# A change to a kernel

A Trainium2 kernel in raw Bass. Each change is traced through the code before it is run; then its result is given, and at the end why.

## The inputs

From the reference program:

~~~python
kernel_name = 'mk_adj_resnorm_d4_adj_r2_2b3fbe'
~~~

The reference program's inputs, by name, type and shape:

~~~text
x: float32 [2048, 128]
adj: float32 [2048, 2048]
L0_gnn_gat_W: float32 [3, 128, 128]
L0_gnn_gat_a: float32 [3, 256, 1]
L0_gnn_edge_Wih: float32 [384, 128]
L0_gnn_edge_Whh: float32 [384, 128]
L0_gnn_edge_bih: float32 [384]
L0_gnn_edge_bhh: float32 [384]
L0_gnn_node_Wih: float32 [384, 128]
L0_gnn_node_Whh: float32 [384, 128]
L0_gnn_node_bih: float32 [384]
L0_gnn_node_bhh: float32 [384]
L1_gnn_neigh_W: float32 [128, 128]
L1_gnn_lin_W: float32 [128, 256]
L2_gnn_weight: float32 [128, 128]
L2_gnn_a_l: float32 [128]
L2_gnn_a_r: float32 [128]
L2_gnn_b: float32 [128]
L3_gnn_gcn_w: float32 [128, 128]
L3_gnn_gcn_b: float32 [128]
L3_gnn_ln_g: float32 [128]
L3_gnn_ln_b: float32 [128]
L3_gnn_w_in: float32 [128, 512]
L3_gnn_conv_w: float32 [256, 4]
L3_gnn_conv_b: float32 [256]
L3_gnn_w_xp: float32 [256, 40]
L3_gnn_w_dt: float32 [8, 256]
L3_gnn_b_dt: float32 [256]
L3_gnn_A_log: float32 [256, 16]
L3_gnn_D_skip: float32 [256]
L3_gnn_w_out: float32 [256, 128]
~~~

## The kernel

This version passes the check below. Parts that the changes do not touch are left out, as marked.

~~~python
from contextlib import ExitStack
import numpy as np
import concourse.bass as bass
from concourse import mybir
ALU = mybir.AluOpType
ACT = mybir.ActivationFunctionType
AXL = mybir.AxisListType
F32 = mybir.dt.float32
BF16 = mybir.dt.bfloat16
I32 = mybir.dt.int32
P = 128
N = 2048
NT = N // P
CH = 512
NCH = N // CH
HEADS = 3
ROWS = 1 + 2 * 3 * HEADS
MASKED = 9.0e15
DI = 2
STATES = 16
DTR = 8
TAPS = 4
PAD = 4
HW0 = 0
EBP0 = HW0 + HEADS * N
EBM0 = EBP0 + HEADS * N
W0 = EBM0 + HEADS * N
A20 = W0 + 6 * N
B20 = A20 + 4 * N
QT0 = B20 + 4 * N // 2
BIGW = QT0 + 4 * CH
ATG0 = EBP0
PM0 = ATG0 + 2 * NT * CH
X0 = NT * N
XT0 = X0 + N
A10 = XT0 + N
SC0 = XT0 + N
assert PM0 + NT * CH <= X0 and A10 + 4 * N <= BIGW and SC0 + 4 * N <= BIGW
def gnn_program(nc, t, out):
    ctx = ExitStack()
    with ctx:
        ctx.enter_context(nc.allow_non_contiguous_dma(reason="small weight vectors, laid out once"))
        def sb(name, shape, dt=F32):
            return ctx.enter_context(nc.sbuf_tensor(name, shape, dt))
        def sem(name):
            return ctx.enter_context(nc.semaphore(name))
        big = sb("big", [P, BIGW])
        PS = ctx.enter_context(nc.psum_tensor("PS", [P, 8, CH], F32))
        at_dram = nc.dram_tensor("at_dram", (N, N), F32, kind="Internal").ap()
        e_dram = nc.dram_tensor("e_dram", (6, N), F32, kind="Internal").ap()
        b_dram = nc.dram_tensor("b_dram", (NCH, STATES, CH), F32, kind="Internal").ap()
        ns = sb("ns", [P, N])
# ... lines 53 to 66 left out
        dgt = sb("dgt", [P, P])
# ... lines 68 to 74 left out
        rstd = sb("rstd", [P, NT])
        cst = sb("cst", [P, 2])
        bj = sb("bj", [P, NT])
        dj = sb("dj", [P, NT])
        ci = sb("ci", [P, NT])
        zi = sb("zi", [P, NT])
        w_xp = sb("w_xp", [P, DI, 40])
        neg = sb("neg", [96, 96], BF16)
        sel = sb("sel", [96, STATES, P], BF16)
        conv_b = sb("conv_b", [P, DI])
        dskip = sb("dskip", [P, DI])
        ln_g = sb("ln_g", [P, 1])
        ln_b = sb("ln_b", [P, 1])
        spare = smask[:].rearrange("p s t c -> p (s t c)").bitcast(F32)
        na = spare[:, 0:DI * STATES].rearrange("p (b n) -> p b n", b=DI)
        state = spare[:, DI * STATES:2 * DI * STATES].rearrange("p (n b) -> p n b", b=DI)
        def region(at, words):
            return big[:, at:at + words]
        X = region(X0, N).rearrange("p (t f) -> p t f", f=P)
        XT = region(XT0, N)
        AT = region(0, NT * N).rearrange("p (t i) -> p t i", i=N)
        SC = region(SC0, 4 * N)
# ... lines 97 to 117 left out
        dch = sem("dch")
# ... lines 119 to 134 left out
        st_mm = sem("st_mm")
        var_ready, std_ready, x_ready = sem("var_ready"), sem("std_ready"), sem("x_ready")
        out_sem = sem("out_sem")
        b2_in = sem("b2_in")
        l1_a, l1_add, l1_aev, l1_b = sem("l1_a"), sem("l1_add"), sem("l1_aev"), sem("l1_b")
        l1_h, l1_hev, l1_mm = sem("l1_h"), sem("l1_hev"), sem("l1_mm")
        l2_aev, l2_b, l2_mm, l2_rb, l2_rbev = sem("l2_aev"), sem("l2_b"), sem("l2_mm"), sem("l2_rb"), sem("l2_rbev")
        l2_v, l2_vec, l2_x, l2_xev = sem("l2_v"), sem("l2_vec"), sem("l2_x"), sem("l2_xev")
        gru_step = sem("gru_step")
        ones_ready, walb_ready, x_plus_b = sem("ones_ready"), sem("walb_ready"), sem("x_plus_b")
        q2_act, q2_added, q2_ready, q2_used = sem("q2_act"), sem("q2_added"), sem("q2_ready"), sem("q2_used")
        rest_added, sums_read, z_mm = sem("rest_added"), sem("sums_read"), sem("z_mm")
        w2_in, w3_in, w4_in, cw_in = sem("w2_in"), sem("w3_in"), sem("w4_in"), sem("cw_in")
        sel_ready, neg_ready, xps_ready, dg_ready, wconv_ready = (sem("sel_ready"), sem("neg_ready"), sem("xps_ready"),
                                                                  sem("dg_ready"), sem("wconv_ready"))
        ones_in_dbc, na_exp, na_ready = sem("ones_in_dbc"), sem("na_exp"), sem("na_ready")
        a_mm, a_ev, g_mm, g_ev, h_ready, ht_mm, ht_ev = (sem("a_mm"), sem("a_ev"), sem("g_mm"), sem("g_ev"), sem("h_ready"),
                                                         sem("ht_mm"), sem("ht_ev"))
# ... lines 153 to 161 left out
        skip_mm, y_mm, y_done, yg_ready, o_mm, o_added = (sem("skip_mm"), sem("y_mm"), sem("y_done"), sem("yg_ready"),
                                                          sem("o_mm"), sem("o_added"))
        block = ctx.enter_context(nc.Block())
        def transpose_into(bank, col, src):
            return nc.tensor.transpose(PS[:, bank, col:col + P], src, ident[:])
        H1, AHT = SC[:, 0:N], SC[:, N:2 * N]
        q2 = [SC[:, N * k:N * (k + 1)] for k in range(4)]
        gate_r, gate_z, gru_t, gru_n = ([SC[:, CH * (2 * k + g):CH * (2 * k + g + 1)] for g in range(2)] for k in range(4))
        gru_s = SC[:, 8 * CH:9 * CH]
        walb, b2b = wt[:, 0, :], wt[:, 1, :]
        gcn_w, w_in = wt[:, 2, :], wt[:, 3:7, :]
        w_out, gcn_b, ones_row = wt[:, 7:9, :], wt[0:1, 9, :], wt[0:1, 10, :]
        def strip(c, j, n=1):
            return AT[:, j:j + n, c * CH:(c + 1) * CH]
# ... lines 176 to 192 left out
        STEPS = STATES * NCH
        POOLS = (1, 4, 6)
        def on_pool(k):
            return k % 8 in POOLS and k < STEPS - 3
        def pool_before(k):
            return sum(on_pool(i) for i in range(k))
        def dve_before(k):
            return k - pool_before(k)
        xtiles = X.rearrange("p t f -> p (t f)")
        SPLIT = 1536
        def act_copy(o, i, **kw):
            return nc.scalar.activation(o, i, ACT.Copy, **kw)
        def later_loads(sp):
            sp.dma_start(dgt[:], t["L2_gnn_weight"]).then_inc(w2_in, 16)
            sp.wait_ge(gru_out, 10)
            sp.dma_start(b2b, t["L2_gnn_b"].partition_broadcast(P)).then_inc(b2_in, 16)
            sp.dma_start(gcn_w, t["L3_gnn_gcn_w"]).then_inc(w3_in, 16)
            sp.dma_start(w_in, t["L3_gnn_w_in"].rearrange("k (b m) -> k b m", m=P)).then_inc(w3_in, 16)
            sp.dma_start(w_out, t["L3_gnn_w_out"].rearrange("(b d) m -> d b m", d=P)).then_inc(w3_in, 16)
            sp.dma_start(gcn_b, t["L3_gnn_gcn_b"].rearrange("(o f) -> o f", o=1)).then_inc(w3_in, 16)
            sp.dma_start(ln_g[:], t["L3_gnn_ln_g"].rearrange("(f o) -> f o", o=1)).then_inc(w3_in, 16)
            sp.dma_start(ln_b[:], t["L3_gnn_ln_b"].rearrange("(f o) -> f o", o=1)).then_inc(w3_in, 16)
            sp.dma_start(na, t["L3_gnn_A_log"].rearrange("(b d) k -> d b k", d=P)).then_inc(w3_in, 16)
            for name, v in (("conv_b", conv_b), ("D_skip", dskip)):
                sp.dma_start(v[:], t["L3_gnn_" + name].rearrange("(b d) -> d b", d=P)).then_inc(w3_in, 16)
            sp.dma_start(w_xp[:], t["L3_gnn_w_xp"].rearrange("(b d) k -> d b k", d=P)).then_inc(w4_in, 16)
            sp.wait_ge(x_ready, 8)
            sp.dma_start(w_dt[96:96 + DTR, :], t["L3_gnn_w_dt"]).then_inc(w4_in, 16)
            sp.dma_start(w_dt[96 + DTR:97 + DTR, :], t["L3_gnn_b_dt"].rearrange("(o f) -> o f", o=1)).then_inc(w4_in, 16)
            sp.wait_ge(x_ready, 12)
            sp.dma_start(cwb, t["L3_gnn_conv_w"].partition_broadcast(P)).then_inc(cw_in, 16)
            out_tiles = out.rearrange("(t p) f -> p t f", p=P)
            def store(c):
                sp.wait_ge(x_ready, 12 + c + 1 if c < NCH - 1 else 12 + NCH + 1)
                sp.dma_start(out_tiles[:, 4 * c:4 * c + 4, :], xo[c]).then_inc(out_sem, 16)
            for c in range(NCH):
                sp.wait_ge(dbc_ev, c + 1)
                sp.dma_start(b_dram[c], dbc[0:STATES, :]).then_inc(b_out, 16)
                sp.wait_ge(b_out, 16 * (c + 1))
                for r in range(4):
                    group = 4 * c + r
                    if group >= 2:
                        sp.wait_ge(dbu_ready, 4 * group - 4)
                    sp.dma_start(bb[group % 2], b_dram[c, 4 * r:4 * r + 4, :].partition_broadcast(P)).then_inc(b_in[group % 2], 16)
                    if r == 2 and c:
                        store(c - 1)
            store(NCH - 1)
            sp.wait_ge(out_sem, 64)
        def later_pool(pool):
            nc.gpsimd.memset(sel[:], 0.0).then_inc(sel_ready, 1)
            nc.gpsimd.memset(neg[:], 0.0).then_inc(neg_ready, 1)
            for p in range(3):
                pool.wait_ge(sel_ready, p + 1)
                nc.gpsimd.affine_select(out=sel[:], in_=sel[:], compare_op=ALU.not_equal, fill=1.0,
                                        base=-(32 * p + STATES), pattern=[[-1, STATES], [0, P]],
                                        channel_multiplier=1).then_inc(sel_ready, 1)
            pool.wait_ge(neg_ready, 1)
            nc.gpsimd.affine_select(out=neg[:, 32:96], in_=neg[:, 32:96], compare_op=ALU.not_equal, fill=-1.0, base=-32,
                                    pattern=[[-1, 64]], channel_multiplier=1).then_inc(neg_ready, 1)
            pool.wait_ge(b2_in, 16)
            pool.wait_ge(xt_ev, 12)
            nc.gpsimd.tensor_tensor(X, X, b2b.unsqueeze(1).to_broadcast([P, NT, P]), ALU.add).then_inc(x_plus_b, 1)
            pool.wait_ge(l2_x, 4)
            pool.wait_ge(l2_v, 1)
            for jt in range(1, NT):
                pool.wait_ge(q2_ready, jt + 1)
                if jt > 1:
                    pool.wait_ge(q2_added, jt - 1)
                nc.gpsimd.tensor_tensor(XT[:, 0:SPLIT], (q2[0] if jt == 1 else XT)[:, 0:SPLIT], q2[jt % 4][:, 0:SPLIT],
                                        ALU.add).then_inc(q2_added, 1)
            pool.wait_ge(w3_in, 16 * 9)
            pool.wait_ge(cw_in, 16)
            taps = cwb.rearrange("p d k -> p k d")
            nc.gpsimd.tensor_tensor(wconv, taps, w_in[:, 0:2, :].rearrange("p b m -> p (b m)").unsqueeze(1)
                                    .to_broadcast([P, TAPS, DI * P]), ALU.mult).then_inc(wconv_ready, 1)
            def make_du(c):
                pool.wait_ge(dt_ready, 2 * c + 2)
                pool.wait_ge(u_ready, 2 * c + 2)
                if c >= 2:
                    pool.wait_ge(dbu_ready, STATES * (c - 1))
                nc.gpsimd.tensor_tensor(du[c % 2], dt_[c % 2], u, ALU.mult).then_inc(du_ready, 1)
            def make_dbu(k):
                c, n = k // STATES, k % STATES
                group = k // 4
                if n == 0:
                    pool.wait_ge(du_ready, c + 1)
                if k % 4 == 0:
                    pool.wait_ge(b_in[group % 2], 16 * (group // 2 + 1))
                if k == 2:
                    pool.wait_ge(wconv_ready, 1)
                if k >= 3:
                    pool.wait_ge(scan_done, 2 * (k - 2))
                nc.gpsimd.tensor_tensor(dbu[k % 3], du[c % 2], bb[group % 2][:, k % 4, :].unsqueeze(1).to_broadcast([P, DI, CH]),
                                        ALU.mult).then_inc(dbu_ready, 1)
            def weigh(k):
                pool.wait_ge(scan_done, 2 * (k + 1))
                pool.wait_ge(cc_ready, pool_before(k + 1))
                if pool_before(k):
                    before = max(i for i in range(k) if on_pool(i))
                    pool.wait_ge(y_mm, before + 1)
                nc.gpsimd.tensor_tensor(hcp, cc.unsqueeze(1).to_broadcast([P, DI, CH]), hs[k % 3],
                                        ALU.mult).then_inc(hcp_ready, 1)
            make_du(0)
            for k in range(3):
# ... lines 297 to 304 left out
        def later_act(act):
            def root(k, q):
                act.wait_ge(var_ready, 4 * k + q + 1)
                nc.scalar.activation(rstd[:, 4 * q:4 * q + 4], mv[:, 4 * q:4 * q + 4, 1], ACT.Sqrt,
                                     bias=cst[:, 0:1]).then_inc(std_ready, 1)
            def xt_copy(r, q, bank):
                act.wait_ge(xt_mm, 4 * r + q + 1)
                act_copy(XT[:, q * CH:(q + 1) * CH], PS[:, bank, :]).then_inc(xt_ev, 1)
            def evac(mm, count, dst, q, bank, done):
                act.wait_ge(mm, count)
                act_copy(dst[:, q * CH:(q + 1) * CH], PS[:, bank, :]).then_inc(done, 1)
# ... lines 316 to 338 left out
            def right_factor(q):
                act.wait_ge(l2_rb, q + 1)
                nc.scalar.activation(es[:, q * CH:(q + 1) * CH], PS[:, (5 + q) if q < 3 else 0, :], ACT.Exp,
                                     scale=0.8).then_inc(l2_rbev, 1)
            root(1, 0)
            for q in range(3):
# ... lines 345 to 350 left out
            right_factor(3)
            act.wait_ge(l2_v, 1)
            for dst, src, sc in ((bj, 1, 1.0), (dj, 1, 0.2), (ci, 0, 0.2)):
                nc.scalar.activation(dst[:], PS[:, 4, 0:2 * NT].rearrange("p (t s) -> p t s", s=2)[:, :, src], ACT.Exp,
# ... lines 355 to 357 left out
            act.wait_ge(w3_in, 16 * 9)
            nc.scalar.activation(na, na, ACT.Exp).then_inc(na_exp, 1)
            act.wait_ge(na_exp, 1)
            act_copy(na, na, scale=-1.0).then_inc(na_ready, 1)
            act.wait_ge(l2_vec, 4)
            act.wait_ge(l2_rbev, 4)
            evac(l2_x, 1, ns, 0, 5, l2_xev)
            for jt in range(1, NT, 2):
                if jt >= 4:
                    act.wait_ge(q2_used, jt - 3)
                    act.wait_ge(q2_added, jt - 4)
                    act.wait_ge(rest_added, jt - 4)
                q = q2[jt % 4]
                nc.scalar.activation(q, es[:], ACT.Relu, scale=bj[:, jt:jt + 1], bias=deg[:, jt:jt + 1]).then_inc(q2_act, 1)
                act.wait_ge(q2_act, jt)
                nc.scalar.activation(q, q, ACT.Identity, bias=dj[:, jt:jt + 1]).then_inc(q2_act, 1)
                if jt == 1:
                    for b in range(1, 4):
                        evac(l2_x, b + 1, ns, b, 5 + b % 3, l2_xev)
            act.wait_ge(q2_added, NT - 4)
            act.wait_ge(rest_added, NT - 4)
            for q in range(4):
                evac(l2_mm, q + 1, q2[0], q, q, l2_aev)
            for q in range(4):
                root(2, q)
            def a_copy(c, bank):
                act.wait_ge(a_mm, c + 1)
                if c:
                    act.wait_ge(ht_mm, c)
                act_copy(ahg, PS[:, bank, :]).then_inc(a_ev, 1)
            def relu(c, bank):
                act.wait_ge(g_mm, c + 1)
                nc.scalar.activation(ahg, PS[:, bank, :], ACT.Relu).then_inc(g_ev, 1)
            def inverse_root(ready, count, first, tiles, step, done):
                act.wait_ge(ready, count)
                cols = slice(first, first + tiles)
                nc.scalar.activation(rstd[:, cols], mv[:, cols, 1], ACT.Ln, bias=cst[:, 0:1]).then_inc(step, 1)
                act.wait_ge(step, count)
                nc.scalar.activation(rstd[:, cols], rstd[:, cols], ACT.Exp, scale=-0.5).then_inc(done, 1)
            def ht_copy(c, bank):
                act.wait_ge(ht_mm, c + 1)
                nc.scalar.activation(hT[:, c * CH:(c + 1) * CH], PS[:, bank, :], ACT.Identity, scale=ln_g[:],
                                     bias=ln_b[:]).then_inc(ht_ev, 1)
            def u_out(c, b, bank):
                act.wait_ge(conv_mm, 2 * c + b + 1)
                if c:
                    act.wait_ge(du_ready, c)
                    act.wait_ge(skip_mm, c)
                nc.scalar.activation(u[:, b, :], PS[:, bank, :], ACT.Silu, bias=conv_b[:, b:b + 1]).then_inc(u_ready, 1)
            def z_out(c, b, bank):
                act.wait_ge(zp_mm, 2 * c + b + 1)
                if c >= 2:
                    act.wait_ge(o_mm, c - 1)
                nc.scalar.activation(zg[c % 2][:, b, :], PS[:, bank, :], ACT.Silu).then_inc(zg_ready, 1)
            def dbc_copy(c, bank):
                act.wait_ge(dbc_mm, c + 1)
                act.wait_ge(ones_in_dbc, 1)
                if c:
                    act.wait_ge(b_out, 16 * c)
                    act.wait_ge(dt_mm, 2 * c)
                act_copy(dbc[0:104, :], PS[0:104, bank, :]).then_inc(dbc_ev, 1)
            def piece(c, p, bank):
                if p:
                    act.wait_ge(sub_mm, 2 * c + p)
                elif c >= 2:
                    act.wait_ge(c_mm, STATES * (c - 1))
                act_copy(pieces[c % 2][0:96, :], PS[0:96, bank, :]).then_inc(piece_ev, 1)
            def dt_abs(c, b, bank):
                act.wait_ge(dt_mm, 2 * c + b + 1)
                if c >= 2:
                    act.wait_ge(du_ready, c - 1)
                nc.scalar.activation(dt_[c % 2][:, b, :], PS[:, bank, :], ACT.Abs).then_inc(sp_abs, 1)
            def dt_log(c, b):
                act.wait_ge(sp_abs, 2 * c + b + 1)
                v = dt_[c % 2][:, b, :]
                nc.scalar.activation(v, v, ACT.Exp, scale=-1.0).then_inc(sp_exp, 1)
                act.wait_ge(sp_exp, 2 * c + b + 1)
                nc.scalar.activation(v, v, ACT.Ln, bias=1.0).then_inc(sp_ln, 1)
            def exp_and_log():
                nc.scalar.preload_act_table_set("natural_log_exp_and_others")
            def decay(j):
                k, b = j // 2, j % 2
                c, n = k // STATES, k % STATES
                if n == 0:
                    act.wait_ge(dt_ready, 2 * c + b + 1)
                if j >= 3:
                    act.wait_ge(scan_done, j - 2)
                nc.scalar.activation(PS[:, 5 + j % 3, :], dt_[c % 2][:, b, :], ACT.Exp,
                                     scale=na[:, b, n:n + 1]).then_inc(da_ready, 1)
            def c_copy(k):
                act.wait_ge(c_mm, k + 1)
                act.wait_ge(hcp_ready, pool_before(k))
                act_copy(cc, PS[:, 4, :]).then_inc(cc_ready, 1)
            def save_state(k):
                act.wait_ge(scan_done, 2 * (k + 1))
                act_copy(state[:, k % STATES, :], hs[k % 3][:, :, CH - 1]).then_inc(state_saved, 1)
# ... lines 454 to 518 left out
        def later_pe(pe):
            def xt_fill(r, q, bank, src):
                for b in range(4):
                    m = transpose_into(bank, b * P, src[:, 4 * q + b, :])
                m.then_inc(xt_mm, 1)
            def adjacency_product(weights, q, done):
                pe.wait_ge(diag_back, q + 1)
                for jt in range(4 * q, 4 * q + 4):
                    for c in range(NCH):
                        m = nc.tensor.matmul(PS[:, c, :], weights[:, jt, :], AT[:, jt, c * CH:(c + 1) * CH],
                                             start=(jt == 0), stop=(jt == NT - 1))
                        if jt == NT - 1:
                            m.then_inc(done, 1)
            def tiles_product(q, bank, left, right, done):
                for jt in range(4 * q, 4 * q + 4):
                    m = nc.tensor.matmul(PS[:, bank, jt % 4 * P:(jt % 4 + 1) * P], left[:, jt * P:(jt + 1) * P], right,
                                         start=True, stop=True)
                m.then_inc(done, 1)
# ... lines 537 to 541 left out
            with pe.Fori(0, NCH) as c:
                for g in range(2):
# ... lines 544 to 550 left out
                    nc.tensor.matmul(PS[:, 4 * g + 2, :], wt[:, wi + 2, :], xs, start=True, stop=True)
                    nc.tensor.matmul(PS[:, 4 * g + 3, :], wt[:, wh + 2, :], hx, start=True, stop=True).then_inc(gru_mm, 1)
            pe.wait_ge(gru_out, 2 + 8)
            nst = ns[:].rearrange("p (t i) -> p t i", i=P)
# ... lines 555 to 559 left out
            def x_transpose(q):
                pe.wait_ge(x_ready, q + 1)
                xt_fill(1, q, 4 + q, X)
            def features(q):
                pe.wait_ge(xt_ev, 4 + q + 1)
                tiles_product(q, 4 + q, XT, wt[:, 12, :], l1_h)
# ... lines 566 to 585 left out
            for q in range(4):
                pe.wait_ge(x_ready, 4 + q + 1)
                xt_fill(2, q, q, X)
                pe.wait_ge(xt_ev, 8 + q + 1)
                nc.tensor.matmul(PS[:, (5 + q) if q < 3 else 0, :], walb, XT[:, q * CH:(q + 1) * CH], start=True,
                                 stop=True).then_inc(l2_rb, 1)
                for jt in range(4 * q, 4 * q + 4):
                    m = nc.tensor.matmul(PS[:, 4, 2 * jt:2 * jt + 2], XT[:, jt * P:(jt + 1) * P], war[:], start=True,
                                         stop=True)
                if q == 3:
                    m.then_inc(l2_v, 1)
            def values(q):
                if q < 3:
                    pe.wait_ge(l2_rbev, q + 1)
                else:
                    pe.wait_ge(l2_xev, 1)
                tiles_product(q, 5 + q % 3, XT, dgt[:], l2_x)
            values(0)
            pe.wait_ge(l2_vec, 3)
            pe.wait_ge(l2_rbev, 4)
            pe.wait_ge(l2_xev, 1)
            x2 = ns[:].rearrange("p (t f) -> p t f", f=P)
            for jt in range(NT):
                pe.wait_ge(q2_ready, jt + 1)
                pe.wait_ge(l2_xev, jt // 4 + 1)
                for c in range(NCH):
                    m = nc.tensor.matmul(PS[:, c, :], x2[:, jt, :], q2[jt % 4][:, c * CH:(c + 1) * CH], start=(jt == 0),
                                         stop=(jt == NT - 1))
                    if jt == NT - 1:
                        m.then_inc(l2_mm, 1)
                if jt < NT - 1:
                    m.then_inc(q2_used, 1)
                if jt == 0:
                    for q in range(1, 4):
                        values(q)
            pe.wait_ge(q2_added, NT - 1)
            pe.wait_ge(rest_added, NT - 1)
            for it in range(NT):
                m = nc.tensor.matmul(PS[:, 4, it:it + 1], XT[:, it * P:(it + 1) * P], cst[:, 1:2], start=True, stop=True)
            m.then_inc(z_mm, 1)
            nt = q2[0].rearrange("p (t i) -> p t i", i=P)
            for q in range(4):
                pe.wait_ge(l2_aev, q + 1)
                if q == 3:
                    pe.wait_ge(sums_read, 1)
                for b in range(4):
                    m = transpose_into(4 + (q + 1) % 4, b * P, nt[:, 4 * q + b, :])
                m.then_inc(l2_b, 1)
            def a_part(c, bank, first, last):
                for jt in range(first, last):
                    m = nc.tensor.matmul(PS[:, bank, :], X[:, jt, :], AT[:, jt, c * CH:(c + 1) * CH], start=(jt == 0),
                                         stop=(jt == NT - 1))
                if last == NT:
                    m.then_inc(a_mm, 1)
            def gcn(c, bank):
                pe.wait_ge(a_ev, c + 1)
                nc.tensor.matmul(PS[:, bank, :], ones_row, gcn_b.unsqueeze(1).to_broadcast([1, 4, P]), start=True, stop=False)
                for s in range(4):
                    m = nc.tensor.matmul(PS[:, bank, s * P:(s + 1) * P], ahg[:, s * P:(s + 1) * P], gcn_w, start=False,
                                         stop=(s == 3))
                m.then_inc(g_mm, 1)
            def h_fill(c, bank):
                pe.wait_ge(h_ready, c + 1)
                for s in range(4):
                    m = transpose_into(bank, s * P, ag_tiles[:, s, :])
                m.then_inc(ht_mm, 1)
            def conv_part(c, b, bank, shifts):
                pe.wait_ge(ht_ev, c + 1)
                for s in shifts:
                    skip = s if c == 0 else 0
                    m = nc.tensor.matmul(PS[:, bank, skip:CH], wconv[:, TAPS - 1 - s, b * P:(b + 1) * P],
                                         hT[:, c * CH + skip - s:(c + 1) * CH - s], start=(s == 0), stop=(s == TAPS - 1))
                if shifts[-1] == TAPS - 1:
                    m.then_inc(conv_mm, 1)
            def z_product(c, b, bank):
                nc.tensor.matmul(PS[:, bank, :], w_in[:, 2 + b, :], hT[:, c * CH:(c + 1) * CH], start=True,
                                 stop=True).then_inc(zp_mm, 1)
            def dbc_product(c, bank):
                pe.wait_ge(u_ready, 2 * c + 2)
                for b in range(DI):
                    m = nc.tensor.matmul(PS[0:104, bank, :], xps[:, b, :], u[:, b, :], start=(b == 0), stop=(b == 1))
                m.then_inc(dbc_mm, 1)
            def take_off(c, p, bank):
                pe.wait_ge(piece_ev, 3 * c + p + 1)
                nc.tensor.matmul(PS[0:96, bank, :], neg[64 * p:96, :], pieces[c % 2][64 * p:96, :], start=False, stop=True,
                                 skip_group_check=True).then_inc(sub_mm, 1)
            def dt_product(c, b, bank):
                pe.wait_ge(dbc_ev, c + 1)
                nc.tensor.matmul(PS[:, bank, :], w_dt[96:97 + DTR, b * P:(b + 1) * P], dbc[96:97 + DTR, :], start=True,
                                 stop=True).then_inc(dt_mm, 1)
            def out_product(c, bank, half, done):
                for s in half:
                    for b in range(DI):
                        m = nc.tensor.matmul(PS[:, bank, s * P:(s + 1) * P], zg[c % 2][:, b, s * P:(s + 1) * P], w_out[:, b, :],
                                             start=(b == 0), stop=(b == 1))
                m.then_inc(done, 1)
            def spread(k):
                c = k // STATES
                if k % STATES == 0:
                    pe.wait_ge(piece_ev, 3 * (c + 1))
                if k:
                    if on_pool(k - 1):
                        pe.wait_ge(cc_ready, pool_before(k))
                    else:
                        pe.wait_ge(hcd_ready, dve_before(k))
                nc.tensor.matmul(PS[:, 4, :], sel[:, k % STATES, :], pieces[c % 2][0:96, :], start=True,
                                 stop=True).then_inc(c_mm, 1)
# ... lines 693 to 790 left out
        def later_dve(dve, link):
            def norm(k, v, ready, residual):
                def scale(q):
                    dve.wait_ge(std_ready, 4 * k + q + 1)
                    link(nc.vector.reciprocal(rstd[:, 4 * q:4 * q + 4], rstd[:, 4 * q:4 * q + 4]))
                    for i in range(4 * q, 4 * q + 4):
                        m = nc.vector.tensor_scalar(v[:, i, :], v[:, i, :], mv[:, i, 0:1], rstd[:, i:i + 1],
                                                    ALU.subtract, ALU.mult)
                    m.then_inc(ready, 1)
                for q in range(4):
                    if q == 1:
                        scale(0)
                    residual(q)
                    if q > 1:
                        scale(q - 1)
                    for i in range(4 * q, 4 * q + 4):
                        m = nc.vector.bn_stats(stats[:, i, :], v[:, i, :])
                    link(m)
                    for i in range(4 * q, 4 * q + 4):
                        m = nc.vector.bn_aggr(mv[:, i, :], stats[:, i, :])
                    m.then_inc(var_ready, 1)
                scale(3)
            def add_scaled(q, bank, factors):
                for i in range(4 * q, 4 * q + 4):
                    m = nc.vector.scalar_tensor_tensor(X[:, i, :], PS[:, bank, i % 4 * P:(i % 4 + 1) * P],
                                                       factors[:, i:i + 1], X[:, i, :], ALU.mult, ALU.add)
                link(m)
            def add_bank(q):
                return nc.vector.tensor_tensor(xtiles[:, q * CH:(q + 1) * CH], PS[:, 4 + q, :],
                                               xtiles[:, q * CH:(q + 1) * CH], ALU.add)
# ... lines 821 to 826 left out
            with dve.Fori(0, NCH) as c:
                steps = [0]
                def chain(ins):
                    steps[0] += 1
                    ins.then_inc(gru_step, 1)
                    dve.wait_ge(gru_step, c * 7 + steps[0])
                for g in range(2):
                    dve.wait_ge(gate, c * 2 + g + 1)
                    chain(nc.vector.scalar_tensor_tensor(gru_t[g], PS[:, 4 * g + 3, :], gb[:, 2 * g + 1, 2:3], gate_r[g],
                                                         ALU.add, ALU.mult))
                    nc.vector.tensor_tensor(gru_t[g], PS[:, 4 * g + 2, :], gru_t[g], ALU.add).then_inc(tanh_in, 1)
                    dve.wait_ge(tanh_out, c * 2 + g + 3)
                    chain(nc.vector.tensor_tensor(gru_t[g], XT[:, bass.ds(c * CH, CH)], gru_n[g], ALU.subtract))
                    chain(nc.vector.tensor_tensor(gru_t[g], gru_t[g], gate_z[g], ALU.mult))
                    if g == 0:
                        nc.vector.tensor_tensor(gru_s, gru_t[0], gru_n[0], ALU.add).then_inc(gru_out, 1)
                    else:
                        chain(nc.vector.tensor_tensor(gru_t[1], gru_t[1], gru_n[1], ALU.add))
                        nc.vector.tensor_tensor(ns[:, bass.ds(c * CH, CH)], gru_t[1], gru_s, ALU.add).then_inc(gru_out, 1)
                assert steps[0] == 7
            def diagonal_back(b):
                dve.wait_ge(at_in[b], 16)
                for jt in range(4 * b, 4 * b + 4):
                    blk = AT[:, jt, jt * P:(jt + 1) * P]
                    m = nc.vector.scalar_tensor_tensor(blk, ident[:], dn[:, jt:jt + 1], blk, ALU.mult, ALU.add)
                m.then_inc(diag_back, 1)
            def after_gru(q):
                if q == 2:
                    diagonal_back(0)
                dve.wait_ge(st_mm, q + 1)
                add_scaled(q, 4 + q, dn)
# ... lines 858 to 865 left out
                m.then_inc(l1_add, 1)
            dve.wait_ge(l1_add, 4)
            def after_layer1(q):
                dve.wait_ge(l1_b, q + 1)
                add_scaled(q, q, rdeg)
            norm(1, X, x_ready, after_layer1)
            def add_rest(jt):
                if jt == 1:
                    dve.wait_ge(l2_x, 4)
                    dve.wait_ge(l2_v, 1)
                else:
                    dve.wait_ge(rest_added, jt - 1)
                dve.wait_ge(q2_ready, jt + 1)
                nc.vector.tensor_tensor(XT[:, SPLIT:], (q2[0] if jt == 1 else XT)[:, SPLIT:], q2[jt % 4][:, SPLIT:],
                                        ALU.add).then_inc(rest_added, 1)
            dve.wait_ge(l2_vec, 3)
            dve.wait_ge(l2_rbev, 4)
            for jt in range(NT):
                if jt >= 4:
                    dve.wait_ge(q2_used, jt - 3)
                    dve.wait_ge(q2_added, max(jt - 4, 1))
                if jt % 2 == 0:
                    link(nc.vector.tensor_scalar(q2[jt % 4], es[:], bj[:, jt:jt + 1], dj[:, jt:jt + 1], ALU.mult, ALU.max))
                else:
                    dve.wait_ge(q2_act, jt + 1)
                nc.vector.scalar_tensor_tensor(q2[jt % 4], AT[:, jt, :], 0.0, q2[jt % 4], ALU.not_equal,
                                               ALU.mult).then_inc(q2_ready, 1)
                if jt >= 2:
                    add_rest(jt - 1)
            add_rest(NT - 1)
            dve.wait_ge(z_mm, 1)
            nc.vector.tensor_tensor(zi[:], PS[:, 4, 0:NT], ci[:], ALU.mult).then_inc(sums_read, 1)
            dve.wait_ge(sums_read, 1)
            link(nc.vector.tensor_scalar(zi[:], zi[:], 1e-12, None, ALU.max))
            link(nc.vector.reciprocal(zi[:], zi[:]))
            link(nc.vector.tensor_tensor(zi[:], zi[:], ci[:], ALU.mult))
            dve.wait_ge(x_plus_b, 1)
            def after_layer2(q):
                dve.wait_ge(l2_b, q + 1)
                add_scaled(q, 4 + (q + 1) % 4, zi)
            norm(2, X, x_ready, after_layer2)
            for b in range(DI):
                m = nc.vector.tensor_scalar(dg[:, b, :], ident[:], dskip[:, b:b + 1], None, ALU.mult)
            m.then_inc(dg_ready, 1)
            dve.wait_ge(w4_in, 16 * 3)
            for k in range(3):
                nc.vector.tensor_copy(xps[:, :, 32 * k:32 * (k + 1)], w_xp[:, :, DTR:DTR + 32])
            nc.vector.tensor_copy(xps[:, :, 96:104], w_xp[:, :, 0:DTR]).then_inc(xps_ready, 1)
            dve.wait_ge(a_mm, 1)
            nc.vector.memset(dbc[96:97 + DTR], 1.0).then_inc(ones_in_dbc, 1)
            def spread_of(v, first, count, done):
                for i in range(count):
                    m = nc.vector.bn_stats(stats[:, first + i, :], v[:, i, :])
                link(m)
                for i in range(count):
                    m = nc.vector.bn_aggr(mv[:, first + i, :], stats[:, first + i, :])
                m.then_inc(done, 1)
            def rescale(v, first, count, ready):
                for i in range(count):
                    m = nc.vector.tensor_scalar(v[:, i, :], v[:, i, :], mv[:, first + i, 0:1], rstd[:, first + i:first + i + 1],
                                                ALU.subtract, ALU.mult)
                m.then_inc(ready, 1)
            def h_spread(c):
                dve.wait_ge(g_ev, c + 1)
                spread_of(ag_tiles, 4 * c, 4, h_var)
            def h_rescale(c):
                dve.wait_ge(h_root, c + 1)
                rescale(ag_tiles, 4 * c, 4, h_ready)
            def softplus(c, b, bank):
                dve.wait_ge(sp_ln, 2 * c + b + 1)
                v = dt_[c % 2][:, b, :]
                nc.vector.scalar_tensor_tensor(v, PS[:, bank, :], 0.0, v, ALU.max, ALU.add).then_inc(dt_ready, 1)
            def scan(k):
                c, n = k // STATES, k % STATES
                dve.wait_ge(dbu_ready, k + 1)
                if k >= 3:
                    dve.wait_ge(state_saved, min(k - 2, STEPS - STATES))
                    if on_pool(k - 3):
                        dve.wait_ge(hcp_ready, pool_before(k - 2))
                    else:
                        dve.wait_ge(hcd_ready, dve_before(k - 2))
                if c:
                    dve.wait_ge(state_saved, k - STATES + 1)
                for b in range(DI):
                    j = 2 * k + b
# ... lines 951 to 953 left out
            def weigh(k):
                dve.wait_ge(scan_done, 2 * (k + 1))
                dve.wait_ge(c_mm, k + 1)
                own = dve_before(k)
                if own >= 2:
                    before = [i for i in range(k) if not on_pool(i)][-2]
                    dve.wait_ge(y_mm, before + 1)
                nc.vector.tensor_tensor(hc[own % 2], PS[:, 4, :].unsqueeze(1).to_broadcast([P, DI, CH]), hs[k % 3],
                                        ALU.mult).then_inc(hcd_ready, 1)
            def gated(c, cols, done):
                nc.vector.tensor_tensor(zg[c % 2][:, :, cols], PS[:, 2:4, cols], zg[c % 2][:, :, cols], ALU.mult).then_inc(done, 1)
            def residual(c, bank, first, count, done):
                tile = 4 * c + first
                link(nc.vector.tensor_tensor(xo[c][:, first:first + count, :],
                                             PS[:, bank, first * P:(first + count) * P].rearrange("p (s f) -> p s f", f=P),
                                             X[:, tile:tile + count, :], ALU.add))
# ... lines 970 to 1136 left out
            def softmax(it, k, tiles):
                for j in tiles:
                    s = 2 * (k % 3) + j
                    act.wait_ge(x_done, it * 12 + 2 * k + j + 1)
                    e = nc.scalar.activation(w[s], w[s], ACT.Exp, bias=ymin[:, s:s + 1], scale=-1.0,
                                             accum_out=zsum[:, s:s + 1])
                    if j == 1:
                        e.then_inc(exp_done, 1)
            def evacuate(it, k, parts):
                for v in parts:
                    act.wait_ge(tr2, it * 48 + 8 * k + v + 25)
                    act.wait_ge(qt_used, it * 48 + 8 * k + v + 1)
                    nc.scalar.activation(qt[v % 4], PS[:, v % 4, :], ACT.Copy).then_inc(qt_ready, 1)
            def support(it, pair):
                act.wait_ge(qt_used, it * 48 + 24 * pair + 28)
                act.wait_ge(er_ready, 4)
                nc.scalar.activation(es[:, bass.ds(it * CH + 256 * pair, 256)], PS[:, 4 + pair, 0:256], ACT.Copy,
                                     scale=1.0 / HEADS).then_inc(es_out, 1)
# ... lines 1155 to 1190 left out
            def head_features(k):
                for jt in range(4 * k, 4 * k + 4):
                    b = jt % 4
                    if b < 2:
                        pe.wait_ge(su_act, 3 + (2 * k - 1 + b if k else 0))
                    elif k:
                        pe.wait_ge(su_dve, 4 + 2 * k - 3 + b)
                    nc.tensor.matmul(PS[:, 4 + b, 0:HEADS * P], XT[:, jt * P:(jt + 1) * P],
                                     raw[:, 16:19, :].rearrange("p h f -> p (h f)"), start=True,
                                     stop=True).then_inc(su_mm, 1)
# ... lines 1201 to 1266 left out
                    def fill(v):
                        pe.wait_ge(qt_ready, it * 48 + 8 * k + v + 1)
                        for c in range(2):
                            for j in range(2):
                                m = transpose_into(v % 4, 256 * c + j * P, w[2 * (k % 3) + j][:, (2 * v + c) * P:(2 * v + c + 1) * P])
                        m.then_inc(tr2, 1)
                    def multiply(v):
                        pe.wait_ge(qt_ready, it * 48 + 8 * k + v + 5)
                        if h == 0 and v == 0:
                            pe.wait_ge(es_out, it * 2 + k // 3 + 1)
                        for c in range(2):
                            jt = 2 * v + c
                            m = nc.tensor.matmul(PS[:, 4 + k // 3, 0:256], hw[:, jt, h, :], qt[v % 4][:, 256 * c:256 * c + 256],
                                                 start=(h == 0 and jt == 0), stop=(h == 2 and jt == NT - 1))
                        m.then_inc(qt_used, 1)
# ... lines 1282 to 1291 left out
            def link(ins):
                count[0] += 1
                ins.then_inc(dch, 1)
                dve.wait_ge(dch, count[0])
# ... lines 1296 to 1328 left out
            def rows_out(g):
                dve.wait_ge(ah_done, g + 1)
                nc.vector.tensor_copy(ns[:, g * CH:(g + 1) * CH], PS[:, 4 + g % 2, :]).then_inc(l1_ev, 1)
                dve.wait_ge(e1_done, g + 1)
                dve.wait_ge(deg_done, 4)
                nc.vector.tensor_copy(es[0:ROWS, g * CH:(g + 1) * CH], PS[0:ROWS, 6 + g % 2, :]).then_inc(l1_ev, 1)
# ... lines 1335 to 1375 left out
                def chain(it, ins):
                    steps[0] += 1
                    ins.then_inc(signed_step, 1)
                    dve.wait_ge(signed_step, it * 84 + steps[0])
# ... lines 1380 to 1416 left out
                def weights(it, k, j):
                    pair, h = k // 3, k % 3
                    if j == 0:
                        dve.wait_ge(exp_done, it * 6 + k + 1)
                        nc.vector.reciprocal(rz[:, 2 * h:2 * h + 2], zsum[:, 2 * h:2 * h + 2]).then_inc(rz_done, 1)
                        dve.wait_ge(rz_done, it * 6 + k + 1)
                    s = 2 * h + j
                    m = nc.vector.scalar_tensor_tensor(w[s], w[s], rz[:, s:s + 1], aw[pair][:, j, :], ALU.mult, ALU.mult)
                    if j == 1:
                        m.then_inc(q_done, 1)
                def four_tiles(it, last):
                    for k in range(6):
                        for j in range(2):
                            if k < 5 or not last:
                                logits(it, k + 1, j)
                            weights(it, k, j)
# ... lines 1433 to 1446 left out
_INS = ["x", "adj", "L0_gnn_gat_W", "L0_gnn_gat_a", "L0_gnn_edge_Wih", "L0_gnn_edge_Whh", "L0_gnn_edge_bih",
# ... lines 1448 to 1451 left out
def kernel(**inputs):
# ... lines 1453 to 1458 left out
    for name in _INS:
        a = _np.ascontiguousarray(inputs[name])
        arrays[f"in_{name}"] = a
        aps[name] = nc.dram_tensor(f"in_{name}", a.shape, _mybir.dt.from_np(a.dtype), kind="ExternalInput").ap()
    out = nc.dram_tensor("out_x", (N, P), F32, kind="ExternalOutput").ap()
# ... lines 1464 to 1467 left out
~~~

## The check

Each version is built for the chip and then run in the instruction-level simulator with its race detector on. The run must end, and the outputs must be finite and agree with the reference within bounds. A version can fail by a data race, a semaphore race, a deadlock, NaN or inf, wrong values, a read of memory that it has not written, or a refusal by the build. The simulator fills memory that was never written with NaN and refuses most reads of bytes that still belong to an earlier tile.

## Change 1, to the kernel above

~~~diff
--- before.py
+++ after.py
@@ -28,7 +28,7 @@
 A20 = W0 + 6 * N
 B20 = A20 + 4 * N
 QT0 = B20 + 4 * N // 2
-BIGW = QT0 + 4 * CH
+BIGW = QT0 + 4 * CH + NT
 ATG0 = EBP0
 PM0 = ATG0 + 2 * NT * CH
 X0 = NT * N
@@ -78,7 +78,6 @@
         dj = sb("dj", [P, NT])
         ci = sb("ci", [P, NT])
         zi = sb("zi", [P, NT])
-        w_xp = sb("w_xp", [P, DI, 40])
         neg = sb("neg", [96, 96], BF16)
         sel = sb("sel", [96, STATES, P], BF16)
         conv_b = sb("conv_b", [P, DI])
@@ -87,6 +86,7 @@
         ln_b = sb("ln_b", [P, 1])
         spare = smask[:].rearrange("p s t c -> p (s t c)").bitcast(F32)
         na = spare[:, 0:DI * STATES].rearrange("p (b n) -> p b n", b=DI)
+        w_xp = spare[:, 2 * DI * STATES:2 * DI * STATES + DI * 40].rearrange("p (b k) -> p b k", b=DI)
         state = spare[:, DI * STATES:2 * DI * STATES].rearrange("p (n b) -> p n b", b=DI)
         def region(at, words):
             return big[:, at:at + words]
@@ -138,12 +138,11 @@
         b2_in = sem("b2_in")
         l1_a, l1_add, l1_aev, l1_b = sem("l1_a"), sem("l1_add"), sem("l1_aev"), sem("l1_b")
         l1_h, l1_hev, l1_mm = sem("l1_h"), sem("l1_hev"), sem("l1_mm")
-        l2_aev, l2_b, l2_mm, l2_rb, l2_rbev = sem("l2_aev"), sem("l2_b"), sem("l2_mm"), sem("l2_rb"), sem("l2_rbev")
+        l2_mm, l2_rb, l2_rbev, ones_col = sem("l2_mm"), sem("l2_rb"), sem("l2_rbev"), sem("ones_col")
         l2_v, l2_vec, l2_x, l2_xev = sem("l2_v"), sem("l2_vec"), sem("l2_x"), sem("l2_xev")
         gru_step = sem("gru_step")
         ones_ready, walb_ready, x_plus_b = sem("ones_ready"), sem("walb_ready"), sem("x_plus_b")
-        q2_act, q2_added, q2_ready, q2_used = sem("q2_act"), sem("q2_added"), sem("q2_ready"), sem("q2_used")
-        rest_added, sums_read, z_mm = sem("rest_added"), sem("sums_read"), sem("z_mm")
+        q2_act, q2_ready, q2_used = sem("q2_act"), sem("q2_ready"), sem("q2_used")
         w2_in, w3_in, w4_in, cw_in = sem("w2_in"), sem("w3_in"), sem("w4_in"), sem("cw_in")
         sel_ready, neg_ready, xps_ready, dg_ready, wconv_ready = (sem("sel_ready"), sem("neg_ready"), sem("xps_ready"),
                                                                   sem("dg_ready"), sem("wconv_ready"))
@@ -165,7 +164,10 @@
         def transpose_into(bank, col, src):
             return nc.tensor.transpose(PS[:, bank, col:col + P], src, ident[:])
         H1, AHT = SC[:, 0:N], SC[:, N:2 * N]
-        q2 = [SC[:, N * k:N * (k + 1)] for k in range(4)]
+        q2 = [SC[:, 0:N], SC[:, N:2 * N], SC[:, 2 * N:3 * N], XT]
+        x2 = region(SC0 + 3 * N, NT * (P + 1)).rearrange("p (t f) -> p t f", f=P + 1)
+        def sums(it, cols):
+            return PS[:, it // 3, it % 3 * (P + 1) + cols.start:it % 3 * (P + 1) + cols.stop]
         gate_r, gate_z, gru_t, gru_n = ([SC[:, CH * (2 * k + g):CH * (2 * k + g + 1)] for g in range(2)] for k in range(4))
         gru_s = SC[:, 8 * CH:9 * CH]
         walb, b2b = wt[:, 0, :], wt[:, 1, :]
@@ -199,7 +201,6 @@
         def dve_before(k):
             return k - pool_before(k)
         xtiles = X.rearrange("p t f -> p (t f)")
-        SPLIT = 1536
         def act_copy(o, i, **kw):
             return nc.scalar.activation(o, i, ACT.Copy, **kw)
         def later_loads(sp):
@@ -215,7 +216,7 @@
             sp.dma_start(na, t["L3_gnn_A_log"].rearrange("(b d) k -> d b k", d=P)).then_inc(w3_in, 16)
             for name, v in (("conv_b", conv_b), ("D_skip", dskip)):
                 sp.dma_start(v[:], t["L3_gnn_" + name].rearrange("(b d) -> d b", d=P)).then_inc(w3_in, 16)
-            sp.dma_start(w_xp[:], t["L3_gnn_w_xp"].rearrange("(b d) k -> d b k", d=P)).then_inc(w4_in, 16)
+            sp.dma_start(w_xp, t["L3_gnn_w_xp"].rearrange("(b d) k -> d b k", d=P)).then_inc(w4_in, 16)
             sp.wait_ge(x_ready, 8)
             sp.dma_start(w_dt[96:96 + DTR, :], t["L3_gnn_w_dt"]).then_inc(w4_in, 16)
             sp.dma_start(w_dt[96 + DTR:97 + DTR, :], t["L3_gnn_b_dt"].rearrange("(o f) -> o f", o=1)).then_inc(w4_in, 16)
@@ -249,17 +250,11 @@
             pool.wait_ge(neg_ready, 1)
             nc.gpsimd.affine_select(out=neg[:, 32:96], in_=neg[:, 32:96], compare_op=ALU.not_equal, fill=-1.0, base=-32,
                                     pattern=[[-1, 64]], channel_multiplier=1).then_inc(neg_ready, 1)
+            pool.wait_ge(x_ready, 4)
+            nc.gpsimd.memset(x2[:, :, P], 1.0).then_inc(ones_col, 1)
             pool.wait_ge(b2_in, 16)
             pool.wait_ge(xt_ev, 12)
             nc.gpsimd.tensor_tensor(X, X, b2b.unsqueeze(1).to_broadcast([P, NT, P]), ALU.add).then_inc(x_plus_b, 1)
-            pool.wait_ge(l2_x, 4)
-            pool.wait_ge(l2_v, 1)
-            for jt in range(1, NT):
-                pool.wait_ge(q2_ready, jt + 1)
-                if jt > 1:
-                    pool.wait_ge(q2_added, jt - 1)
-                nc.gpsimd.tensor_tensor(XT[:, 0:SPLIT], (q2[0] if jt == 1 else XT)[:, 0:SPLIT], q2[jt % 4][:, 0:SPLIT],
-                                        ALU.add).then_inc(q2_added, 1)
             pool.wait_ge(w3_in, 16 * 9)
             pool.wait_ge(cw_in, 16)
             taps = cwb.rearrange("p d k -> p k d")
@@ -361,23 +356,21 @@
             act_copy(na, na, scale=-1.0).then_inc(na_ready, 1)
             act.wait_ge(l2_vec, 4)
             act.wait_ge(l2_rbev, 4)
-            evac(l2_x, 1, ns, 0, 5, l2_xev)
+            def value_copy(q):
+                act.wait_ge(l2_x, q + 1)
+                act_copy(x2[:, 4 * q:4 * q + 4, 0:P], PS[:, 6 + q % 2, :].rearrange("p (t f) -> p t f", f=P)).then_inc(l2_xev, 1)
+            value_copy(0)
+            value_copy(1)
             for jt in range(1, NT, 2):
+                if jt == 3:
+                    for q in range(2, 4):
+                        value_copy(q)
                 if jt >= 4:
                     act.wait_ge(q2_used, jt - 3)
-                    act.wait_ge(q2_added, jt - 4)
-                    act.wait_ge(rest_added, jt - 4)
                 q = q2[jt % 4]
                 nc.scalar.activation(q, es[:], ACT.Relu, scale=bj[:, jt:jt + 1], bias=deg[:, jt:jt + 1]).then_inc(q2_act, 1)
                 act.wait_ge(q2_act, jt)
                 nc.scalar.activation(q, q, ACT.Identity, bias=dj[:, jt:jt + 1]).then_inc(q2_act, 1)
-                if jt == 1:
-                    for b in range(1, 4):
-                        evac(l2_x, b + 1, ns, b, 5 + b % 3, l2_xev)
-            act.wait_ge(q2_added, NT - 4)
-            act.wait_ge(rest_added, NT - 4)
-            for q in range(4):
-                evac(l2_mm, q + 1, q2[0], q, q, l2_aev)
             for q in range(4):
                 root(2, q)
             def a_copy(c, bank):
@@ -595,42 +588,29 @@
                 if q == 3:
                     m.then_inc(l2_v, 1)
             def values(q):
-                if q < 3:
-                    pe.wait_ge(l2_rbev, q + 1)
+                if q < 2:
+                    pe.wait_ge(l2_rbev, q + 2)
                 else:
-                    pe.wait_ge(l2_xev, 1)
-                tiles_product(q, 5 + q % 3, XT, dgt[:], l2_x)
+                    pe.wait_ge(l2_xev, q - 1)
+                tiles_product(q, 6 + q % 2, XT, dgt[:], l2_x)
             values(0)
+            values(1)
             pe.wait_ge(l2_vec, 3)
             pe.wait_ge(l2_rbev, 4)
-            pe.wait_ge(l2_xev, 1)
-            x2 = ns[:].rearrange("p (t f) -> p t f", f=P)
+            pe.wait_ge(ones_col, 1)
             for jt in range(NT):
                 pe.wait_ge(q2_ready, jt + 1)
                 pe.wait_ge(l2_xev, jt // 4 + 1)
-                for c in range(NCH):
-                    m = nc.tensor.matmul(PS[:, c, :], x2[:, jt, :], q2[jt % 4][:, c * CH:(c + 1) * CH], start=(jt == 0),
-                                         stop=(jt == NT - 1))
-                    if jt == NT - 1:
+                for it in range(NT):
+                    m = nc.tensor.matmul(sums(it, slice(0, P + 1)), q2[jt % 4][:, it * P:(it + 1) * P], x2[:, jt, :],
+                                         start=(jt == 0), stop=(jt == NT - 1), skip_group_check=True)
+                    if jt == NT - 1 and it % 4 == 3:
                         m.then_inc(l2_mm, 1)
                 if jt < NT - 1:
                     m.then_inc(q2_used, 1)
                 if jt == 0:
-                    for q in range(1, 4):
+                    for q in range(2, 4):
                         values(q)
-            pe.wait_ge(q2_added, NT - 1)
-            pe.wait_ge(rest_added, NT - 1)
-            for it in range(NT):
-                m = nc.tensor.matmul(PS[:, 4, it:it + 1], XT[:, it * P:(it + 1) * P], cst[:, 1:2], start=True, stop=True)
-            m.then_inc(z_mm, 1)
-            nt = q2[0].rearrange("p (t i) -> p t i", i=P)
-            for q in range(4):
-                pe.wait_ge(l2_aev, q + 1)
-                if q == 3:
-                    pe.wait_ge(sums_read, 1)
-                for b in range(4):
-                    m = transpose_into(4 + (q + 1) % 4, b * P, nt[:, 4 * q + b, :])
-                m.then_inc(l2_b, 1)
             def a_part(c, bank, first, last):
                 for jt in range(first, last):
                     m = nc.tensor.matmul(PS[:, bank, :], X[:, jt, :], AT[:, jt, c * CH:(c + 1) * CH], start=(jt == 0),
@@ -869,40 +849,31 @@
                 dve.wait_ge(l1_b, q + 1)
                 add_scaled(q, q, rdeg)
             norm(1, X, x_ready, after_layer1)
-            def add_rest(jt):
-                if jt == 1:
-                    dve.wait_ge(l2_x, 4)
-                    dve.wait_ge(l2_v, 1)
-                else:
-                    dve.wait_ge(rest_added, jt - 1)
-                dve.wait_ge(q2_ready, jt + 1)
-                nc.vector.tensor_tensor(XT[:, SPLIT:], (q2[0] if jt == 1 else XT)[:, SPLIT:], q2[jt % 4][:, SPLIT:],
-                                        ALU.add).then_inc(rest_added, 1)
             dve.wait_ge(l2_vec, 3)
             dve.wait_ge(l2_rbev, 4)
             for jt in range(NT):
                 if jt >= 4:
                     dve.wait_ge(q2_used, jt - 3)
-                    dve.wait_ge(q2_added, max(jt - 4, 1))
                 if jt % 2 == 0:
                     link(nc.vector.tensor_scalar(q2[jt % 4], es[:], bj[:, jt:jt + 1], dj[:, jt:jt + 1], ALU.mult, ALU.max))
                 else:
                     dve.wait_ge(q2_act, jt + 1)
                 nc.vector.scalar_tensor_tensor(q2[jt % 4], AT[:, jt, :], 0.0, q2[jt % 4], ALU.not_equal,
                                                ALU.mult).then_inc(q2_ready, 1)
-                if jt >= 2:
-                    add_rest(jt - 1)
-            add_rest(NT - 1)
-            dve.wait_ge(z_mm, 1)
-            nc.vector.tensor_tensor(zi[:], PS[:, 4, 0:NT], ci[:], ALU.mult).then_inc(sums_read, 1)
-            dve.wait_ge(sums_read, 1)
-            link(nc.vector.tensor_scalar(zi[:], zi[:], 1e-12, None, ALU.max))
-            link(nc.vector.reciprocal(zi[:], zi[:]))
-            link(nc.vector.tensor_tensor(zi[:], zi[:], ci[:], ALU.mult))
             dve.wait_ge(x_plus_b, 1)
             def after_layer2(q):
-                dve.wait_ge(l2_b, q + 1)
-                add_scaled(q, 4 + (q + 1) % 4, zi)
+                dve.wait_ge(l2_mm, q + 1)
+                tiles, cols = range(4 * q, 4 * q + 4), slice(4 * q, 4 * q + 4)
+                for it in tiles:
+                    m = nc.vector.tensor_tensor(zi[:, it:it + 1], sums(it, slice(P, P + 1)), ci[:, it:it + 1], ALU.mult)
+                link(m)
+                link(nc.vector.tensor_scalar(zi[:, cols], zi[:, cols], 1e-12, None, ALU.max))
+                link(nc.vector.reciprocal(zi[:, cols], zi[:, cols]))
+                link(nc.vector.tensor_tensor(zi[:, cols], zi[:, cols], ci[:, cols], ALU.mult))
+                for it in tiles:
+                    m = nc.vector.scalar_tensor_tensor(X[:, it, :], sums(it, slice(0, P)), zi[:, it:it + 1], X[:, it, :],
+                                                       ALU.mult, ALU.add)
+                link(m)
             norm(2, X, x_ready, after_layer2)
             for b in range(DI):
                 m = nc.vector.tensor_scalar(dg[:, b, :], ident[:], dskip[:, b:b + 1], None, ALU.mult)
~~~

### Trace

1. The hunks in order.
   - `BIGW` grows by `NT` = 16 words.
   - `w_xp` moves into `spare` words 64 to 143, and its load loses `[:]`.
   - `l2_aev`, `l2_b`, `q2_added`, `rest_added`, `sums_read` and `z_mm` go; `ones_col` comes.
   - `q2[3]` becomes `XT`. `x2` becomes a 129-column-per-tile view at `SC0 + 3 * N`. `sums(it, cols)` packs three tiles per PSUM bank.
   - `SPLIT` goes. Pool: the adds go, and a memset of `x2[:, :, P]` comes.
   - Act: `value_copy` goes from banks 6/7 to `x2`; the evacuation of banks 0 to 3 goes.
   - PE: `values` uses banks 6/7. The product writes 16 groups of 129 columns, and `l2_mm` is raised at it = 3, 7, 11, 15. The transposes go.
   - DVE: `add_rest` and the `zi` block go; `after_layer2` reads `sums` directly.

2. Space. `QT0` = 21N, so `BIGW` = 22N + 16. `SC0` = 18N, so `x2` starts at 21N and takes 16 * 129 = 2064 = N + 16 words. It ends exactly at `BIGW`. The asserts hold, and net growth is small because `w_xp` (80 words) left.

3. `w_xp` in `spare`: `na` holds 0:32, `state` 32:64 and `w_xp` 64:144, which are disjoint. The load sits behind the same `sp.wait_ge(gru_out, 10)` as the load of `na`. The shape of `smask` and its other readers are left out, so its width is not checked here.

4. Does `q2[3]` = `XT` overwrite XT before `values(2)` and `values(3)` read it? Act at jt = 3 first runs `value_copy(2)` and `value_copy(3)`; the latter waits `l2_x` 4, raised by the last matmul of `values(3)`. Only then does it write `q2[3]`. DVE at jt = 3 waits `q2_act` 4, which follows. `act.wait_ge(l2_x, q + 1)` closes this one.

5. Deadlock around those waits? PE at jt = 0 needs `q2_ready` 1 (DVE, even tile, no dependence on Act's loop), `l2_xev` 1 and `ones_col` 1. It then runs `values(2)` on `l2_xev` 1 and `values(3)` on `l2_xev` 2, both given by the first two copies. Act at jt = 3 receives `l2_x` 4. PE at jt = 8 needs `l2_xev` 3 and at jt = 12 needs 4, both already issued by Act before jt = 5. At jt = 15, Act waits `q2_used` 12, given by PE after jt = 11. No cycle appears.

6. Banks on entry. `right_factor` used 5, 6, 7 and 0. `values(0)` on bank 6 waits `l2_rbev` 2, and `values(1)` on bank 7 waits 3. The product waits `l2_rbev` 4 and `l2_vec` 3, so bank 0, bank 5 and the three vector reads of bank 4 are finished.

7. The ones column. Pool writes column 128 of each tile after `x_ready` 4, and PE waits `ones_col` 1. Act writes columns 0 to 127 only. Every byte of `x2[:, jt, :]` has a writer before its read. Other views of words 21N and up lie in left-out lines.

8. Operands. `lhsT` is a 128x128 block of `q2`, and `rhs` is 129 columns; the output is 129 fp32 columns. The third group of a bank ends at column 387, below 512. Each DVE instruction takes only one PSUM tensor. These are legal.

9. Accumulation bits. At jt = 0, `start=(jt == 0)` holds for it = 0, 1 and 2, all in bank 0 on all quadrants. The Trainium skill's PSUM page says a first matmul clears the bits of the whole 2 KiB bank over its quadrants. So it = 1 clears the bits of it = 0, and it = 2 clears those of both.
   - At jt = 1, it = 0 has `start=False` with its bits clear, so it overwrites its jt = 0 partial sum. The same happens to it = 1; it = 2 keeps its sum.
   - Over 16 tiles, banks 0 to 4 lose two tiles each. Bank 5 holds only it = 15 and loses nothing. Ten tiles lose the contribution of nodes 0 to 127, in both numerator and denominator.
   - `skip_group_check=True` changes no bits. This is finite and wrong.

10. The hand-off at jt = 15. `if jt == NT - 1 and it % 4 == 3: m.then_inc(l2_mm, 1)`. `l2_mm` reaches 1 when it = 3 finishes. Tile 3 is in bank 3 // 3 = 1, and so are tiles 4 and 5, whose matmuls PE issues next with no wait.
    - DVE passes `dve.wait_ge(l2_mm, q + 1)` with q = 0 and reads `sums(3, slice(P, P + 1))`, later `sums(3, slice(0, P))`, both in bank 1.
    - Is anything ordering that read against PE's it = 4 and 5? `x_plus_b` comes from Pool and says nothing of these two PE matmuls; `link` is DVE's own chain. Nothing does.
    - `l2_mm` 2 comes at it = 7 in bank 2, while it = 8 in bank 2 is still to be written. `l2_mm` 3 comes at it = 11, the last of bank 3, and is clean. Value 4 is the end.
    - The columns are disjoint but the bank and quadrants are the same. The same PSUM page says a TensorE write and a VectorE read of one bank and quadrant collide even on disjoint columns, and that guarding must go by bank.

11. Removed waits. PE used to wait `l2_aev` q + 1, so banks 0 to 3 were empty before later work. Now DVE reads banks 0 to 5 through `after_layer2(3)`, and `norm` raises `x_ready` 9 in `scale(0)`, before `residual(1)`. The callers of `a_part` and their banks are in left-out lines, so a second conflict there remains open.

12. `ci` is the third `l2_vec`, and DVE waits for 3. `zi` slices are chained through `link`. The arithmetic per tile is otherwise the old formula.

13. Weighing. Two faults stand on printed lines. The lost partial sums of step 9 show only when outputs are compared. The unordered access to bank 1 of step 10 arises during the run, at the first `after_layer2`, and no wait orders it on any schedule. It should be reported first as a PSUM bank conflict. If conflicts were judged only by bytes, wrong values would be the expected failure instead.

Verdict before the run: it fails with a data race (chance of passing: 4 in 100).

### Result

The version failed with a data race.

~~~text
PsumBankConflict: PSUM bank conflict (core 0): DVE READ(PS) and the earlier PE WRITE(PS) both use PSUM bank 1, partitions 0-31, and nothing orders them: the earlier instruction is PE instruction #2181 and engine DVE is only synchronized with PE instructions through #2179.
Prior Instruction I-3785 :  PE Matmult out=[dt.float32@PS_set+770:[[4096, 128], [1, 129]]] in=[dt.float32@big_set+44943:[[45072, 128], [1, 129]], dt.float32@big_set+35456:[[45072, 128], [1, 128]]] start_tensor_calc=False stop_tensor_calc=True tile_size=(128, 128) tile_position=(0, 0) 
Current Instruction I-6245 : DVE TensorTensor out=[dt.float32@zi_set+3:[[16, 128], [1, 1]]] in=[dt.float32@PS_set+640:[[4096, 128], [1, 1]], dt.float32@ci_set+3:[[16, 128], [1, 1]]] op=AluOpType.mult  update:S[dch]++1
~~~

## Trying a fix

Step 10: PE #2179 is it = 3, #2181 is it = 5 (PS+770), and DVE reads PS+640 of tile 3. `l2_mm` must follow whole banks: it = 5, 8, 11, 15. Step 9's start flags and step 11's likely early bank reuse are mended too.

~~~diff
--- before.py
+++ after.py
@@ -604,6 +604,6 @@
                 for it in range(NT):
                     m = nc.tensor.matmul(sums(it, slice(0, P + 1)), q2[jt % 4][:, it * P:(it + 1) * P], x2[:, jt, :],
-                                         start=(jt == 0), stop=(jt == NT - 1), skip_group_check=True)
-                    if jt == NT - 1 and it % 4 == 3:
+                                         start=(jt == 0 and it % 3 == 0), stop=(jt == NT - 1), skip_group_check=True)
+                    if jt == NT - 1 and it in (5, 8, 11, 15):
                         m.then_inc(l2_mm, 1)
                 if jt < NT - 1:
@@ -612,4 +612,5 @@
                     for q in range(2, 4):
                         values(q)
+            pe.wait_ge(x_ready, 11)
             def a_part(c, bank, first, last):
                 for jt in range(first, last):
~~~

Each of the four `l2_mm` counts now follows the last write to every bank its reader opens, and one start per bank keeps all partial sums. `x_ready` 11 comes after `after_layer2(3)`, whose progress needs no later PE work, so the new wait should neither deadlock nor let PE reuse banks 0 to 5 early. The main risk is left-out views that overlap `XT`, `x2` or `spare`, which the first stop may have hidden. Chance of passing: 80 in 100.

The patched version passed the check.

The run confirms that the new `l2_mm` points, the start flags and the added wait pass together; the patched version was not run on a chip. No hunk was tested alone. The first two cure the faults of steps 10 and 9. `pe.wait_ge(x_ready, 11)` rests on a guess at left-out callers of `a_part` and may order more than needed. Waits at those callers, per bank, are an alternative.

## Why change 1 failed

The skill's PSUM page gives the rule: two engines must be ordered per bank and quadrant, disjoint columns included. Before the change each `l2_mm` step followed the last matmul of a whole bank `c`. A second rule, from the same page, is that `start` clears the written bits of the whole bank over its quadrants, so of the groups open there at once only the first matmul may carry it. On a chip an overlap raises `PSUM_COLLISION` and can return wrong reads, and the lost terms give wrong sums whatever the timing.

The trace in hindsight. Step 10 decided it and holds. Step 9's count of ten tiles (two in each of banks 0 to 4) holds on recount, but no run showed that fault alone, because the first run stopped at the bank conflict. One remark is false, with no bearing on the result: step 2 speaks of small net growth, but `big` gains 16 words while the 80 words of `w_xp` go, so the allocation shrinks by 64 words per partition. Steps 6 and 12 relied on `l2_vec` increments in left-out lines. The patched version keeps the places of `w_xp` and `x2`, so the doubts of steps 3 and 7 close for the simulator only. Step 11's doubt is not decided: the patched version adds a wait there, and whether it was needed stays open.

To carry over. When PSUM groups are repacked so that several share a bank, check each read against every write to that bank and quadrant: raise the semaphore after the last of them, or make the later writes wait for the read. Where the groups are open at once, let only the first matmul in the bank and quadrant carry `start`, with disjoint columns; a group that is complete before the next one starts loses nothing by the next one's `start`.
